# A change to a kernel

A Trainium2 kernel in raw Bass. Each change is traced through the code before it is run; then its result is given, and at the end why.

## The inputs

From the reference program:

~~~python
kernel_name = 'mk_flamingo_gated_d2_seqx_r4_f7d096'
~~~

The reference program's inputs, by name, type and shape:

~~~text
x: float32 [1, 2048, 256]
ctx_2048: float32 [1, 1601, 512]
mask_BxS2_if0: int32 [1, 1601]
mask_BxS2_ik0: int32 [1, 1601]
g_xattn: float32 [2]
g_ffn: float32 [2]
L0_xattn_W_in: float32 [256, 256]
L0_xattn_b_in: float32 [256]
L0_xattn_g_res: float32 [256]
L0_xattn_g_init: float32 [512]
L0_ffn_router_w: float32 [256, 8]
L0_ffn_router_b: float32 [8]
L0_ffn_w1: float32 [8, 256, 2048]
L0_ffn_w2: float32 [8, 1024, 256]
L1_xattn_b: float32 [1]
L1_ffn_rw1: float32 [256, 1024]
L1_ffn_rb1: float32 [1024]
L1_ffn_rw2: float32 [1024, 8]
L1_ffn_rb2: float32 [8]
L1_ffn_w1: float32 [8, 256, 1024]
L1_ffn_b1: float32 [8, 1024]
L1_ffn_w2: float32 [8, 1024, 256]
L1_ffn_b2: float32 [8, 256]
~~~

## The kernel

This version passes the check below. Parts that the changes do not touch are left out, as marked.

~~~python
from contextlib import ExitStack
import numpy as np
import concourse.bass as bass
from concourse import mybir
F32 = mybir.dt.float32
F32R = mybir.dt.float32r
I32 = mybir.dt.int32
U32 = mybir.dt.uint32
BF16 = mybir.dt.bfloat16
ALU = mybir.AluOpType
ACT = mybir.ActivationFunctionType
AX = mybir.AxisListType
P = 128
D = 256
T = 2048
NC = T // P
S2 = 1601
NK = 13
REM = S2 - 12 * P
E = 8
FF = 1024
NT0 = T // P + E - 1
NT1 = 2 * T // P + E - 1
EPS = 1e-5
MASKED = -1e30
BEYOND = -3e38
C_ID, C_L, C_L2, C_U, C_ONE = 0, 128, 256, 384, 512
C_SEG, C_IO8, C_IOT, C_TP, C_SEG16 = 640, 896, 904, 944, 960
C_PAD, C_LAST, C_UI, C_I128 = 1088, 1089, 1090, 1218
C_SEL = 1346
C_N = 1354
SMN = 3048
def constants():
    c = np.zeros((P, C_N), np.float32)
    dt = -np.log(-np.expm1(-0.001))
    a = np.exp(-dt)
    j = np.arange(P)
    gap = (j[None, :] - j[:, None]).astype(np.float64)
    c[:, C_ID:C_ID + P] = np.eye(P)
    c[:, C_L:C_L + P] = np.where(gap >= 0, np.power(a, np.maximum(gap, 0)), 0.0)
    c[:, C_L2:C_L2 + P] = np.power(a, np.minimum(gap + P, 60.0))
    c[:, C_U:C_U + P] = gap > 0
    c[:, C_ONE:C_ONE + P] = 1.0
    seg = np.ones((E, 32), np.float32)
    seg[:, 0] = 0.0
    c[:, C_SEG:C_SEG + E * 32] = seg.reshape(-1)
    c[:, C_SEG16:C_SEG16 + E * 16] = seg[:, :16].reshape(-1)
    c[:, C_IO8:C_IO8 + E] = np.arange(E)
    c[:, C_IOT:C_IOT + 40] = np.arange(40)
    c[:, C_TP:C_TP + NC] = np.arange(NC)[None, :] * P + j[:, None] + 1
    c[REM:, C_PAD] = BEYOND
    c[P - 1, C_LAST] = 1.0
    c[:, C_UI:C_UI + P] = gap >= 0
    c[:, C_I128:C_I128 + P] = j[None, :]
    c[:, C_SEL:C_SEL + E] = j[:, None] % 32 == np.arange(E)[None, :]
    return c
class Chain:
    def __init__(self, sem):
        self.sem, self.n = sem, 0
    def step(self, e, made):
        self.n += 1
        made.then_inc(self.sem, 1)
        e.wait_ge(self.sem, self.n)
def build(nc, cst, x, ctx_2048, plen, kmask, g_xattn, g_ffn, W_in, b_in, g_res, g_init, rw0, rb0, w01, w02,
          att_b, rw1, rb1, rw2, rb2, w11, w12, b12, out):
    es = ExitStack()
    with es:
        def sb(name, shape, dt=F32):
            return es.enter_context(nc.sbuf_tensor(name, shape, dt))[:, :]
        def sem(name):
            return es.enter_context(nc.semaphore(name))
        X = sb("X", [P, NC * D]).rearrange("p (c d) -> p c d", d=D)
        WS = [sb(f"WS{i}", [P, 6144]) for i in range(2)]
        KS = sb("KS", [P, E * NK * P], F32R).rearrange("p (h k) -> p h k", h=E)
        V = sb("V", [P, NK * D]).rearrange("p (c d) -> p c d", d=D)
        Z0 = sb("Z0", [P, 4096])
        Z1 = sb("Z1", [P, 4096])
        QS = [sb(f"QS{i}", [P, 2048], F32R).rearrange("p (h q) -> p h q", h=4) for i in range(2)]
        AK = [sb(f"AK{i}", [P, 1024], F32R).rearrange("p (h c) -> p h c", h=8) for i in range(2)]
        AU = [sb(f"AU{i}", [P, 512], F32R).rearrange("p (h c) -> p h c", h=4) for i in range(2)]
        MBH = sb("MBH", [P, 2 * NK], F32R)
        CT = sb("CT", [P, C_N])
        SM = sb("SM", [P, SMN])
        SI = sb("SI", [P, 168], I32)
        CK = Z1[:, 0:NK * D].rearrange("p (c d) -> p c d", d=D)
        PQ = es.enter_context(nc.psum_tensor("PQ", [P, 2048], F32))[:, :]
        PB = [PQ[:, 512 * i:512 * i + 512] for i in range(4)]
        PB += [es.enter_context(nc.psum_tensor(f"PB{i}", [P, 512], F32))[:, :] for i in range(4, 8)]
        def scratch(name, rows):
            return nc.dram_tensor(name, [rows, D], F32, kind="Internal").ap()
        dep_d, xn0, xn1, yd = (scratch(n, r) for n, r in (
            ("dep_d", NK * P), ("xn0", P + T), ("xn1", P + T), ("yd", P + T)))
        at = [0]
        def sm(n):
            at[0] += n
            assert at[0] <= SMN, at[0]
            return SM[:, at[0] - n:at[0]]
        ident, ones = CT[:, C_ID:C_ID + P], CT[:, C_ONE:C_ONE + P]
        gates, tg, attb, gres = sm(4), sm(4), sm(1), sm(2)
        rw0s, rb0s, rb1s, rb2s = sm(16), sm(8), sm(8), sm(8)
        ssk, ssv, rs, mb = sm(NK), sm(NK), sm(NK), sm(NK)
        st6, mv, rst, rst2, nh = sm(NC * 6), sm(NC * 2), sm(NC), sm(NC), sm(16)
        flag = sm(4)
        lg, la, OH = sm(NC * E), sm(NC * E), sm(2 * NC * E)
        inc, rk = sm(2 * NC * E), sm(2 * NC * E)
        m1, m2, pr, tt, pos = sm(NC), sm(NC), sm(2 * NC), sm(NC), sm(2 * NC)
        nti, bi, bas, far = sm(E), sm(E), sm(E), sm(E)
        tile, lane, tabp, row = sm(2 * NC), sm(2 * NC), sm(40), sm(2 * NC)
        mxx, sc7 = sm(40), sm(280)
        VW = V.rearrange("p c d -> p (c d)")
        plugi, posi, eidi, ntii, mski = SI[:, 0:16], SI[:, 16:48], SI[:, 48:88], SI[:, 88:96], SI[:, 96:109]
        tabi = SI[:, 128:168]
        leni, poi, poh = SI[:, 109:122], SI[:, 56:69], SI[:, 69:82]
        lenf, vv, hi, lo = sm(NK), sm(NK), sm(NK), sm(NK)
        hst, cn, wrp = sm(NC), sm(NC), sm(4)
        hoh = sm(NK * NC).rearrange("p (j c) -> p j c", c=NC)
        LOH = Z0[:, 2304:2304 + NK * P].rearrange("p (j q) -> p j q", q=P)
        iota128 = CT[:, C_I128:C_I128 + P]
        Win = Z0[:, 0:512].rearrange("p (k n) -> p k n", k=2)
        gIB, bIB = Z0[:, 512:768], Z0[:, 768:1024]
        U3 = [Z0[:, 1024 + 256 * i:1280 + 256 * i] for i in range(3)]
        DR = [Z0[:, 1792 + 256 * i:2048 + 256 * i] for i in range(2)]
        zero = Z1[:, 3584:3840]
        HIN = [WS[1][:, 256 * i:256 * i + 256] for i in range(4)]
        HT = [WS[1][:, 1024 + 256 * i:1280 + 256 * i] for i in range(4)]
        DG = [WS[1][:, 2048 + 256 * i:2304 + 256 * i] for i in range(4)]
        XN, XT = HIN, HT
        FXL = [Z0[:, 256 * i:256 * i + 256] for i in range(2)] + [Z1[:, 3328:3584], Z1[:, 3840:4096]]
        FXT = [Z0[:, 512 + 256 * i:768 + 256 * i] for i in range(2)]
        FS = [Z0[:, 1024 + 512 * i:1536 + 512 * i] for i in range(4)]
        FY = [Z0[:, 3072 + 256 * i:3328 + 256 * i] for i in range(2)]
        FB = [Z0[:, 3584 + 256 * i:3840 + 256 * i] for i in range(2)]
        RW1 = Z0[:, 0:2048].rearrange("p (k n) -> p k n", k=2)
        QT = [Z0[:, 2048 + 128 * i:2176 + 128 * i] for i in range(2)]
        REC, OT = Z0[:, 2304:2816], Z0[:, 2816:3328]
        MP = [Z0[:, 3328 + 16 * i:3344 + 16 * i] for i in range(2)]
        MX = Z0[:, 3360:3364]
        RT = Z0[:, 3368:3384]
        GR0 = [WS[1][:, 2048 + 256 * i:2304 + 256 * i] for i in range(NC)]
        PT = [Z1[:, 512 * i:512 * i + 512] for i in range(8)]
        PT += [WS[0][:, 2048 + 512 * i:2560 + 512 * i] for i in range(8)]
        ACC = [WS[i][:, 0:2048] for i in range(2)]
        PIECE = 402
        XR = [WS[1][:, 5120 + 256 * i:5376 + 256 * i] for i in range(4)]
        XG = [WS[1][:, o:o + 1024].rearrange("p (k q) -> p k q", k=2) for o in (2048, 3072, 4096, 0)]
        HR = [Z1[:, 512 * i:512 * i + 512] for i in range(8)]
        RW2 = VW[:, 2560:2816].rearrange("p (f e) -> p f e", e=32)
        LT = Z0[:, 2048:2560]
# ... lines 149 to 167 left out
        v_xn, t_xn, a_xt, t_lg = sem("v_xn"), sem("t_xn"), sem("a_xt"), sem("t_lg")
        v_la, a_ex, v_oh, t_rank, v_slot, t_tab, v_tab, v_eid = (
            [sem(f"{n}{l}") for l in range(2)] for n in ("v_la", "a_ex", "v_oh", "t_rank", "v_slot", "t_tab", "v_tab", "v_eid"))
        v_flag, t_flag, v_mbh, v_ka, t_ka = (sem(n) for n in ("v_flag", "t_flag", "v_mbh", "v_ka", "t_ka"))
        t_tr, a_tr, t_up, t_down, v_y = (
# ... lines 173 to 177 left out
            sem(n) for n in ("t_s", "a_p", "p_acc", "t_v", "a_ot", "a_rec", "t_rec", "v_rt", "t_ot", "v_ot", "v_x3"))
        t_xr, v_xr, v_xg, t_hr, a_hr, t_lm, v_lt, t_lt = (
            sem(n) for n in ("t_xr", "v_xr", "v_xg", "t_hr", "a_hr", "t_lm", "v_lt", "t_lt"))
        vc = Chain(sem("v_own"))
        pc = Chain(sem("p_own"))
        def slot_table(l):
            nt, cc = (NT0, NT1)[l], NC * (1 + l)
            lanes = WS[1][:, 4096 - cc * P:4096].rearrange("p (q n) -> p q n", n=P)
            hot = WS[1][:, 4096:4096 + cc * nt].rearrange("p (q t) -> p q t", t=nt)
            vals = (WS[1][:, 4608:4608 + 2 * cc * nt] if l == 0 else VW[:, 0:2 * cc * nt])
            return lanes, hot, vals.rearrange("p (q s t) -> p q s t", s=2, t=nt)
        bank_of = {}
        def landed(i, slots):
            return 16 * (i // slots + 1)
        def val_done(n, kc, hh):
            before = 80 * n + 4 * kc + 4 * max(0, (kc - 1) // 2)
            return before + hh + (5 if kc and kc % 2 == 0 else 1)
        def acc_done(n, kc, hh):
            return 24 * n + 4 * (max(kc, 1) // 2) + hh + 1
        def on_pool(kc):
            return kc == 0 or kc % 2 == 1
        def interleaved(maxima, scores, values, attended, turned_out, into_x, prepared):
            side = iter(())
# ... lines 201 to 226 left out
        def _(e):
            def turned(ring, key, ins, done):
                b = ring["banks"][ring["n"] % len(ring["banks"])]
                ring["n"] += 1
                bank_of[key] = b
                if ring["free"].get(b):
                    e.wait_ge(*ring["free"][b])
                ring["free"][b] = done
                for i, v in enumerate(ins):
                    t = e.transpose(PB[b][:, i * P:i * P + P], v, ident)
                return t
# ... lines 238 to 290 left out
                        e.wait_ge(v_x1, NC)
                    e.matmul(PB[6][:, b * E:b * E + E], XT[b % 4][:, 0:P], rw0s[:, 0:E], start=True, stop=False)
                    e.matmul(PB[6][:, b * E:b * E + E], XT[b % 4][:, P:2 * P], rw0s[:, E:2 * E], start=False,
                             stop=True).then_inc(t_lg, 1)
            def ranks(l):
                n = E * NC * (1 + l)
                e.wait_ge(v_oh[l], 1)
                e.matmul(PB[4][:, 0:n], CT[:, C_U:C_U + P], OH[:, 0:n], start=True, stop=True)
                e.matmul(PB[5][:, 0:n], ones, OH[:, 0:n], start=True, stop=True).then_inc(t_rank[l], 1)
            def tables(l):
                nt, cc = (NT0, NT1)[l], NC * (1 + l)
                lanes, _, vals = slot_table(l)
                for q in range(cc):
                    if q % 8 == 0:
                        e.wait_ge(v_slot[l], q // 8 + 1)
                    t = e.matmul(PB[6][:, 0:2 * nt], lanes[:, q, :], vals[:, q, :, :].rearrange("p s t -> p (s t)"),
                                 start=q == 0, stop=q == cc - 1)
                t.then_inc(t_tab[l], 1)
            ranks(0)
            tables(0)
            e.wait_ge(v_flag, 1)
            e.matmul(PB[4][0:1, 0:P], flag[:, 0:1], ident, start=True, stop=True).then_inc(t_flag, 1)
            e.wait_ge(v_flag, 2)
            e.matmul(PB[4][:, 0:1], CT[0:1, C_ONE:C_ONE + P], flag[0:1, 1:2], start=True, stop=True).then_inc(t_flag, 1)
            def experts(l, nt, ring, extra):
                up_n = 2 * FF if l == 0 else FF
                def turn_x(i):
                    e.wait_ge(d_xl[l][i % 4], landed(i, 4))
                    turned(ring, ("x", l, i), [FXL[i % 4][:, k * P:k * P + P] for k in range(2)],
                           (a_tr[l], ring["n"] + 1)).then_inc(t_tr[l], 1)
                    bank_of["xt", l, i] = ring["n"]
                def up(c):
# ... lines 323 to 329 left out
                    if l == 1 and c >= 4:
                        e.wait_ge(a_h, c - 3)
                    for part in range(2 - l):
                        bank = PB[2 * (c % 2) + part] if l == 0 else PB[c % 4]
                        for j in range(4):
                            o = part * FF + (4 * n + j) * P
                            for k in range(2):
                                t = e.matmul(bank[:, j * P:j * P + P], w[:, k, o:o + P], FXT[i % 2][:, k * P:k * P + P],
                                             start=k == 0, stop=k == 1)
                        t.then_inc(t_up[l], 1)
                def down(c):
                    i, n = divmod(c, 2)
                    w = WS[i % 2][:, 4096:6144].rearrange("p (c n) -> p c n", c=8)
                    y = PB[6 + i % 2][:, 0:D]
                    e.wait_ge((v_h, a_h)[l], c + 1)
                    if n == 0:
                        e.wait_ge(d_down[l][i % 2], landed(i, 2))
                        if i >= 2:
                            e.wait_ge(v_y[l], i - 1)
                    for j in range(4):
                        t = e.matmul(y, FS[c % 4][:, j * P:j * P + P], w[:, 4 * n + j, :],
                                     start=n == 0 and j == 0, stop=n == 1 and j == 3)
                    t.then_inc(t_down[l], 1)
                turn_x(0)
# ... lines 354 to 362 left out
            def keys(c):
                if c % 2 == 0 and 1 <= c // 2 <= NK:
                    k = c // 2 - 1
                    e.wait_ge(v_ka, k + 1)
                    for f in range(2):
                        t = turned(ring0, ("k", k, f), [AK[k % 2][:, 4 * f + h, :].bitcast(F32) for h in range(4)],
                                   (a_tr[0], ring0["n"] + 1))
                        t.then_inc(t_tr[0], 1)
                        bank_of["kt", k, f] = ring0["n"]
# ... lines 372 to 376 left out
                def turn_q(t4):
                    j = 4 * n + t4
                    e.wait_ge(p_q, j + 1)
                    turned(ring, ("q", j), [AK[j % 2][:, h, :].bitcast(F32) for h in range(4)],
                           (a_q, j + 1)).then_inc(t_q, 1)
                def turn_m(t4):
                    j = 4 * n + t4
                    e.wait_ge(v_m, j + 1)
                    turned(ring, ("m", j), [AU[j % 2][:, h, :].bitcast(F32) for h in range(4)],
                           (a_m, j + 1)).then_inc(t_m, 1)
# ... lines 387 to 408 left out
            def scores(n, kc, hh):
                g = 52 * n + 4 * kc + hh
                if kc == 0 and hh == 0:
                    e.wait_ge(a_m, 4 * n + 4)
                if g >= 3:
                    e.wait_ge(a_p, g - 2)
                e.matmul(PB[g % 3], KS[:, 4 * (n % 2) + hh, kc * P:kc * P + P], QS[n % 2][:, hh, :],
                         start=True, stop=True).then_inc(t_s, 1)
            def summed(n, kc, start, stop, src):
                for hh in range(4):
                    e.matmul(PB[7][32 * hh:32 * hh + 32, :], ones[:, 0:32], src(hh), start=start, stop=stop,
                             tile_position=(0, 32 * hh)).then_inc(t_v, 1)
# ... lines 421 to 437 left out
            def turned_out(n):
                e.wait_ge(a_rec, n + 1)
                for j in range(4):
                    t = e.transpose(PB[7][:, j * P:j * P + P], REC[:, j * P:j * P + P], ident)
                t.then_inc(t_rec, 1)
                e.wait_ge(a_ot, n + 1)
                turned(ring, ("o", n), [OT[:, j * P:j * P + P] for j in range(4)], (v_ot, n + 1)).then_inc(t_ot, 1)
            for _ in maxima(0):
                pass
            def prepared(c):
                e.wait_ge(v_xr, c + 1)
                turned(ring, ("xr", c), [XR[c % 4][:, k * P:k * P + P] for k in range(2)],
                       (v_xg, c + 1)).then_inc(t_xr, 1)
            interleaved(maxima, scores, values, lambda n: None, turned_out, lambda n, part: None, prepared)
            def hidden(m):
                g, f = divmod(m, 8)
                if f == 0:
                    e.wait_ge(v_xg, 4 * g + 4)
                if m == 0:
                    e.wait_ge(d_rw1, 16)
                    e.wait_ge(a_p, 416)
                if m >= 3:
                    e.wait_ge(a_hr, m - 2)
                for k in range(2):
                    t = e.matmul(PB[m % 3], RW1[:, k, f * P:f * P + P], XG[g][:, k, :], start=k == 0, stop=k == 1)
                t.then_inc(t_hr, 1)
            def partial_logits(h):
                g, half = divmod(h, 2)
                e.wait_ge(a_hr, 4 * h + 4)
                if h == 0:
                    e.wait_ge(d_rw2, 16)
                    e.wait_ge(a_ot, 8)
                if half == 0 and g:
                    e.wait_ge(v_lt, g)
                for j in range(4):
                    t = e.matmul(PB[6][32 * j:32 * j + 32, :], RW2[:, 4 * half + j, :], HR[(4 * h + j) % 8],
                                 start=half == 0, stop=half == 1, tile_position=(0, 32 * j))
                t.then_inc(t_lm, 1)
            def logits_of(g):
                e.wait_ge(v_lt, g + 1)
                if g == 0:
                    e.wait_ge(v_rt, 8)
                for t4 in range(4):
                    c = 4 * g + t4
                    t = e.matmul(PB[7][:, c * E:c * E + E], LT[:, t4 * P:t4 * P + P], CT[:, C_SEL:C_SEL + E], start=True,
                                 stop=True)
                t.then_inc(t_lt, 1)
# ... lines 485 to 500 left out
        def _(e):
            def stats(c):
                vc.step(e, e.bn_stats(st6[:, 6 * c:6 * c + 6], X[:, c, :]))
                e.bn_aggr(mv[:, 2 * c:2 * c + 2], st6[:, 6 * c:6 * c + 6]).then_inc(vc.sem, 1)
                vc.n += 1
            def inv_std(a=0, b=NC):
                e.wait_ge(vc.sem, vc.n)
                e.tensor_scalar(rst[:, a:b], var[:, a:b], EPS, None, ALU.add).then_inc(v_pw, 1)
# ... lines 509 to 527 left out
            e.tensor_tensor(LOH, lo.unsqueeze(2).broadcast_to([P, NK, P]),
                            iota128.unsqueeze(1).broadcast_to([P, NK, P]), ALU.is_equal).then_inc(v_loh, 1)
            e.wait_ge(t_plg, 2)
            e.tensor_copy(hst, PB[3][:, 0:NC]).then_inc(v_hst, 1)
# ... lines 532 to 543 left out
            vc.step(e, e.tensor_scalar(tt, tt, 0.0, None, ALU.max))
            e.tensor_copy(plugi, tt).then_inc(v_plug, 1)
            e.wait_ge(d_ctx, 80)
            e.wait_ge(a_ss, 2 * NK)
# ... lines 548 to 551 left out
            def evac_dep(c):
                e.wait_ge(t_dep, c + 1)
                if c >= 2:
                    e.wait_ge(d_dep[c % 2], landed(c - 2, 2))
                e.tensor_tensor(DR[c % 2], PB[6 + c % 2][:, 0:D], bIB, ALU.add).then_inc(v_dep, 1)
# ... lines 557 to 593 left out
            def route(l, rb, nt, logits):
                picks = 1 + l
                cc = NC * picks
                n = E * cc
                l3, a3 = (v.rearrange("p (c e) -> p c e", e=E) for v in (lg, la))
                iota = CT[:, C_IO8:C_IO8 + E].unsqueeze(1).broadcast_to([P, NC, E])
                oh = OH[:, 0:n].rearrange("p (e c) -> p c e", e=E)
                def pick(k, m, done=None):
                    vc.step(e, e.tensor_reduce(m, l3, AX.X, ALU.max))
                    vc.step(e, e.tensor_tensor(a3, l3, m.unsqueeze(2).broadcast_to([P, NC, E]), ALU.is_lt))
                    vc.step(e, e.scalar_tensor_tensor(a3, a3, 100.0, iota, ALU.mult, ALU.add))
                    vc.step(e, e.tensor_reduce(tt, a3, AX.X, ALU.min))
                    vc.step(e, e.tensor_tensor(oh[:, k * NC:(k + 1) * NC, :], iota,
                                               tt.unsqueeze(2).broadcast_to([P, NC, E]), ALU.is_equal))
                vc.step(e, e.tensor_tensor(l3, logits, rb.unsqueeze(1).broadcast_to([P, NC, E]), ALU.add))
                pick(0, m1)
                if picks == 1:
                    e.tensor_tensor(a3, l3, m1.unsqueeze(2).broadcast_to([P, NC, E]), ALU.subtract).then_inc(v_la[l], 1)
                    e.wait_ge(a_ex[l], 1)
                    vc.step(e, e.tensor_reduce(pr[:, 0:NC], a3, AX.X, ALU.add))
                    vc.step(e, e.reciprocal(pr[:, 0:NC], pr[:, 0:NC]))
                else:
                    vc.step(e, e.scalar_tensor_tensor(l3, oh[:, 0:NC, :], -3.0e38, l3, ALU.mult, ALU.add))
                    pick(1, m2)
                    e.tensor_tensor(tt, m2, m1, ALU.subtract).then_inc(v_la[l], 1)
                    e.wait_ge(a_ex[l], 1)
                    vc.step(e, e.tensor_scalar(m1, tt, 1.0, None, ALU.add))
                    vc.step(e, e.reciprocal(pr[:, 0:NC], m1))
                    vc.step(e, e.tensor_tensor(pr[:, NC:2 * NC], pr[:, 0:NC], tt, ALU.mult))
                e.tensor_scalar(pr[:, 0:cc], pr[:, 0:cc], tg[:, 2 + l:3 + l], None, ALU.mult).then_inc(v_oh[l], 1)
                e.wait_ge(t_rank[l], 1)
                seg = CT[:, C_SEG:C_SEG + n] if picks == 2 else CT[:, C_SEG16:C_SEG16 + n]
                vc.step(e, e.tensor_tensor_scan(inc[:, 0:n], seg, PB[5][:, 0:n], 0.0, ALU.mult, ALU.add))
                vc.step(e, e.tensor_tensor(rk[:, 0:n], inc[:, 0:n], PB[5][:, 0:n], ALU.subtract))
                vc.step(e, e.tensor_tensor(rk[:, 0:n], rk[:, 0:n], PB[4][:, 0:n], ALU.add))
                last = inc[:, 0:n].rearrange("p (e c) -> p e c", e=E)[:, :, cc - 1]
                vc.step(e, e.tensor_scalar(ntii, last, float(P - 1), None, ALU.add))
                vc.step(e, e.tensor_single_scalar(ntii, ntii, 7, ALU.arith_shift_right))
                vc.step(e, e.tensor_scalar(nti, ntii, 1.0, -1.0, ALU.max, ALU.add))
                vc.step(e, e.tensor_tensor_scan(bi, ones[:, 0:E], nti, 0.0, ALU.mult, ALU.add))
                vc.step(e, e.tensor_tensor(bas, bi, nti, ALU.subtract))
                vc.step(e, e.tensor_scalar(bas, bas, float(P), float(7 * P), ALU.mult, ALU.add))
                vc.step(e, e.scalar_tensor_tensor(far, CT[:, C_IO8:C_IO8 + E], float(P), bas, ALU.mult, ALU.subtract))
                r3 = rk[:, 0:n].rearrange("p (e c) -> p e c", e=E)
                i3 = inc[:, 0:n].rearrange("p (e c) -> p e c", e=E)
                vc.step(e, e.scalar_tensor_tensor(i3, r3, float(P), far.unsqueeze(2).broadcast_to([P, E, cc]), ALU.is_lt,
                                                  ALU.mult))
                vc.step(e, e.tensor_tensor(r3, r3, bas.unsqueeze(2).broadcast_to([P, E, cc]), ALU.add))
                vc.step(e, e.tensor_tensor(rk[:, 0:n], rk[:, 0:n], inc[:, 0:n], ALU.add))
                vc.step(e, e.tensor_tensor(rk[:, 0:n], rk[:, 0:n], OH[:, 0:n], ALU.mult))
                vc.step(e, e.tensor_reduce(pos[:, 0:cc], rk[:, 0:n].rearrange("p (e c) -> p c e", e=E), AX.X, ALU.add))
                vc.step(e, e.tensor_copy(posi[:, 0:cc], pos[:, 0:cc]))
                vc.step(e, e.tensor_single_scalar(posi[:, 0:cc], posi[:, 0:cc], 7, ALU.arith_shift_right))
                vc.step(e, e.tensor_copy(tile[:, 0:cc], posi[:, 0:cc]))
                vc.step(e, e.scalar_tensor_tensor(lane[:, 0:cc], tile[:, 0:cc], -float(P), pos[:, 0:cc], ALU.mult, ALU.add))
                lanes, hot, vals = slot_table(l)
                if l == 1:
                    for i in range(4):
                        e.wait_ge(d_xn[1][i], landed(NC - 1, 4))
                vc.step(e, e.tensor_tensor(hot, CT[:, C_IOT:C_IOT + nt].unsqueeze(1).broadcast_to([P, cc, nt]),
                                           tile[:, 0:cc].unsqueeze(2).broadcast_to([P, cc, nt]), ALU.is_equal))
                for k in range(picks):
                    vc.step(e, e.tensor_tensor(row[:, k * NC:(k + 1) * NC], CT[:, C_TP:C_TP + NC],
                                               lane[:, k * NC:(k + 1) * NC], ALU.subtract))
                e.scalar_tensor_tensor(vals[:, :, 0, :], row[:, 0:cc].unsqueeze(2).broadcast_to([P, cc, nt]),
                                       float(P - 1), hot, ALU.add, ALU.mult)
                e.tensor_tensor(vals[:, :, 1, :], hot, pr[:, 0:cc].unsqueeze(2).broadcast_to([P, cc, nt]), ALU.mult)
                for q in range(0, cc, 8):
                    e.tensor_tensor(lanes[:, q:q + 8, :], iota128.unsqueeze(1).broadcast_to([P, 8, P]),
                                    lane[:, q:q + 8].unsqueeze(2).broadcast_to([P, 8, P]), ALU.is_equal).then_inc(v_slot[l], 1)
                nd = nt - E
                b7 = sc7[:, 0:nd * 7].rearrange("p (t e) -> p t e", e=7)
                vc.step(e, e.tensor_tensor(b7, CT[:, C_IOT:C_IOT + nd].unsqueeze(2).broadcast_to([P, nd, 7]),
                                           bi[:, 0:7].unsqueeze(1).broadcast_to([P, nd, 7]), ALU.is_ge))
                vc.step(e, e.tensor_reduce(mxx[:, 0:nd], b7, AX.X, ALU.add))
                e.tensor_copy(eidi[:, E:nt], mxx[:, 0:nd]).then_inc(v_eid[l], 1)
                e.wait_ge(t_tab[l], 1)
                e.tensor_scalar(tabi[:, 0:nt], PB[6][:, 0:nt], CT[:, C_TP:C_TP + 1], -1.0, ALU.add,
                                ALU.add).then_inc(v_tab[l], 1)
                e.tensor_copy(tabp[:, 0:nt], PB[6][:, nt:2 * nt]).then_inc(v_tab[l], 1)
            inv_std()
            e.wait_ge(p_pw, 4)
            for c in range(NC):
                if c >= 4:
                    e.wait_ge(t_xn, c - 3)
                    e.wait_ge(d_xn[0][c % 4], landed(c - 4, 4))
                e.tensor_scalar(XN[c % 4], X[:, c, :], mean[:, c:c + 1], rst[:, c:c + 1], ALU.subtract,
                                ALU.mult).then_inc(v_xn, 1)
            e.wait_ge(t_lg, NC)
            route(0, rb0s, NT0, PB[6][:, 0:NC * E].rearrange("p (c e) -> p c e", e=E))
            vc.step(e, e.tensor_scalar(mb[:, 0:NK], mski, -MASKED, MASKED, ALU.mult, ALU.add))
            vc.step(e, e.tensor_scalar(mb[:, 0:NK], mb[:, 0:NK], attb[:, 0:1], None, ALU.add))
            vc.step(e, e.tensor_tensor(mb[:, 12:13], mb[:, 12:13], CT[:, C_PAD:C_PAD + 1], ALU.add))
            vc.step(e, e.tensor_copy(MBH[:, 0:NK], mb))
            vc.step(e, e.tensor_tensor(MBH[:, NK:2 * NK], mb, MBH[:, 0:NK].bitcast(F32), ALU.subtract))
            vc.step(e, e.tensor_copy(ssk, mski))
            e.tensor_reduce(flag[:, 0:1], ssk, AX.X, ALU.max).then_inc(v_flag, 1)
# ... lines 691 to 695 left out
            def experts(l, nt, extra):
                def gated(c):
                    h = FS[c % 4]
                    e.wait_ge(t_up[l], 2 * c + 2)
                    e.wait_ge(a_silu, c + 1)
                    e.tensor_tensor(h, h, PB[2 * (c % 2) + 1], ALU.mult).then_inc(v_h, 1)
                def out_row(i):
                    y = PB[6 + i % 2][:, 0:D]
                    e.wait_ge(t_down[l], 2 * i + 2)
                    if i >= 2:
                        e.wait_ge(d_y[l][i % 2], landed(i - 2, 2))
                    if l == 0:
                        e.tensor_scalar(FY[i % 2], y, tabp[:, i:i + 1], None, ALU.mult).then_inc(v_y[l], 1)
                    else:
                        e.wait_ge(d_bias[i % 2], landed(i, 2))
                        vc.step(e, e.tensor_tensor(FY[i % 2], y, FB[i % 2], ALU.add))
                        e.tensor_scalar(FY[i % 2], FY[i % 2], tabp[:, i:i + 1], None, ALU.mult).then_inc(v_y[l], 1)
                for c in range(2 * nt + 1):
                    if c < 2 * nt and l == 0:
# ... lines 715 to 718 left out
            def keys(c):
                if c % 2 == 1 and c // 2 < NK:
# ... lines 721 to 733 left out
                    e.wait_ge(vc.sem, vc.n)
                    e.tensor_tensor(a[:, :, 64:96], k3, a[:, :, 0:32].bitcast(F32), ALU.subtract).then_inc(v_ka, 1)
            experts(0, NT0, keys)
            def added(c):
                e.wait_ge(d_yd[c // 4], 16)
                e.tensor_tensor(X[:, c, :], X[:, c, :], GR0[c], ALU.add).then_inc(v_x2, 1)
                e.wait_ge(v_x2, c + 1)
                stats(c)
            def query_norms(a, b):
                e.tensor_scalar(rst2[:, a:b], rst[:, a:b], flag[:, 2:3], None, ALU.mult).then_inc(v_qn, 1)
            def split(j):
                au = AU[j % 2]
                mp = MP[j % 2].rearrange("p (h s) -> p h s", s=4)
                e.wait_ge(v_pc, 16 * j + 16)
                if j >= 2:
                    e.wait_ge(t_m, j - 1)
                e.tensor_reduce(MX, mp, AX.X, ALU.max)
                vc.step(e, e.tensor_reduce(au[:, :, 97:98], mp, AX.X, ALU.max))
                e.tensor_tensor(au[:, :, 99:100], MX.unsqueeze(2), au[:, :, 97:98].bitcast(F32),
                                ALU.subtract).then_inc(v_m, 1)
            def maxima(n):
                yield
# ... lines 756 to 769 left out
            def rest_of_x(piece):
                if piece % 3 == 0 and piece < 36:
                    added(4 + piece // 3)
                if piece == 36:
                    inv_std(4, NC)
                if piece == 43:
                    e.wait_ge(p_pw, 6)
                    query_norms(4, NC)
            def into_x(n, part):
                qg, hf = divmod(n, 2)
                v = X[:, 4 * qg:4 * qg + 4, hf * P:hf * P + P]
# ... lines 781 to 783 left out
                elif part == 1:
                    e.wait_ge(t_ot, n + 1)
                    e.wait_ge(v_rt, n + 1)
                    e.tensor_tensor(OT.rearrange("p (g d) -> p g d", d=32),
                                    PB[bank_of["o", n]].rearrange("p (g d) -> p g d", d=32),
                                    RT.unsqueeze(2).broadcast_to([P, 16, 32]), ALU.mult).then_inc(v_ot, 1)
                elif part == 2:
                    e.wait_ge(v_ot, n + 1)
# ... lines 792 to 803 left out
            def normed(c):
                if c == 0:
                    e.wait_ge(p_pw, 7)
                if c == 12:
                    e.wait_ge(p_pw, 8)
                if c >= 4:
                    e.wait_ge(t_xr, c - 3)
                    e.wait_ge(d_xn[1][c % 4], landed(c - 4, 4))
                e.tensor_scalar(XR[c % 4], X[:, c, :], mean[:, c:c + 1], rst[:, c:c + 1], ALU.subtract,
                                ALU.mult).then_inc(v_xr, 1)
            def grouped(c):
                e.wait_ge(t_xr, c + 1)
                e.tensor_copy(XG[c // 4][:, :, c % 4 * P:c % 4 * P + P],
                              PB[bank_of["xr", c]][:, 0:D].rearrange("p (k q) -> p k q", k=2)).then_inc(v_xg, 1)
            def prepared(c):
                if c == 0:
                    inv_std(0, 12)
                    normed(0)
                if c < 11:
                    normed(c + 1)
                grouped(c)
# ... lines 825 to 829 left out
            def partial(g):
                e.wait_ge(t_lm, 2 * g + 2)
                if g:
                    e.wait_ge(t_lt, g)
                e.tensor_copy(LT, PB[6]).then_inc(v_lt, 1)
# ... lines 835 to 845 left out
        def _(e):
            e.dma_start(CT, cst).then_inc(d_cst, 16)
            e.dma_start(CK[:, 0:12, :], ctx_2048[0:12 * P, 0:D].rearrange("(c p) d -> p c d", p=P)).then_inc(d_ctx, 16)
            e.wait_ge(v_pad, 2)
# ... lines 850 to 855 left out
            for l, buf in ((0, xn0), (1, xn1)):
                e.dma_start(buf[0:P, :], zero).then_inc(d_zero[l], 16)
            e.activation(tg, gates, ACT.Tanh).then_inc(a_tg, 1)
            e.wait_ge(d_ctx, 80)
            for c in range(NK):
# ... lines 861 to 875 left out
            def experts(l, nt, extra):
                def turn_x(i):
                    e.wait_ge(t_tr[l], bank_of["xt", l, i])
                    if i >= 2:
                        e.wait_ge(t_up[l], (2 - l) * 2 * (i - 1))
                    e.activation(FXT[i % 2], PB[bank_of["x", l, i]][:, 0:D], ACT.Copy).then_inc(a_tr[l], 1)
                def gated(c):
                    i, n = divmod(c, 2)
                    e.wait_ge(t_up[l], 2 * c + 1 if l == 0 else c + 1)
                    if c >= 4:
                        e.wait_ge(t_down[l], c - 3)
# ... lines 887 to 901 left out
            def keys(c):
                if c % 2 == 0 and 1 <= c // 2 <= NK:
                    k = c // 2 - 1
                    for f in range(2):
                        e.wait_ge(t_tr[0], bank_of["kt", k, f])
                        e.activation(KS[:, 4 * f:4 * f + 4, k * P:k * P + P],
                                     PB[bank_of["k", k, f]].rearrange("p (h k) -> p h k", h=4),
                                     ACT.Copy).then_inc(a_tr[0], 1)
# ... lines 910 to 912 left out
                def turn_q(t4):
                    j = 4 * n + t4
                    e.wait_ge(t_q, j + 1)
                    if n >= 2 and t4 == 0:
                        e.wait_ge(t_s, 52 * (n - 1))
                    e.activation(q[:, :, t4 * P:t4 * P + P], PB[bank_of["q", j]].rearrange("p (h k) -> p h k", h=4),
                                 ACT.Copy).then_inc(a_q, 1)
                def turn_m(t4):
                    j = 4 * n + t4
                    e.wait_ge(t_m, j + 1)
                    e.activation(q[96:128, :, t4 * P:t4 * P + P],
                                 PB[bank_of["m", j]][96:128, :].rearrange("p (h k) -> p h k", h=4),
                                 ACT.Copy).then_inc(a_m, 1)
# ... lines 926 to 935 left out
            def scores(n, kc, hh):
                g = 52 * n + 4 * kc + hh
                e.wait_ge(t_s, g + 1)
                if g >= 16:
                    m, rest = divmod(g - 16, 52)
                    k, h = divmod(rest, 4)
                    e.wait_ge(t_v, val_done(m, k, h))
                    if on_pool(k):
                        e.wait_ge(p_acc, acc_done(m, k, h))
                e.activation(PT[g % 16], PB[g % 3], ACT.Exp).then_inc(a_p, 1)
            def attended(n):
                e.wait_ge(t_v, 80 * n + 80)
                if n:
                    e.wait_ge(v_x3, n)
                e.activation(OT, PB[6], ACT.Copy).then_inc(a_ot, 1)
                e.activation(REC, PB[7], ACT.Copy).then_inc(a_rec, 1)
# ... lines 952 to 960 left out
            e.wait_ge(v_la[1], 1)
            e.activation(tt, tt, ACT.Exp).then_inc(a_ex[1], 1)
            experts(1, NT1, lambda c: None)
        @block.gpsimd
        def _(e):
# ... lines 966 to 978 left out
            def power(v, n):
                e.wait_ge(v_pw, n)
                e.tensor_tensor(v, v, nh[:, 0:v.shape[1]], ALU.pow).then_inc(p_pw, 1)
# ... lines 982 to 993 left out
            def experts(l, nt, xn, into, **add):
                def fetch(i):
                    if i >= 4:
                        e.wait_ge(t_tr[l], bank_of["xt", l, i - 4])
                    e.indirect_dma_start(FXL[i % 4], None, xn, bass.IndirectOffsetOnAxis(
                        ap=tabi[:, i:i + 1].bitcast(U32), axis=0)).then_inc(d_xl[l][i % 4], 16)
                def give(i):
                    e.wait_ge(v_y[l], i + 1)
                    if i:
                        e.wait_ge(d_y[l][(i - 1) % 2], landed(i - 1, 2))
                    e.indirect_dma_start(into, bass.IndirectOffsetOnAxis(ap=tabi[:, i:i + 1].bitcast(U32), axis=0),
                                         FY[i % 2], None, **add).then_inc(d_y[l][i % 2], 16)
                e.wait_ge(v_tab[l], 2)
                for z in d_zero:
                    e.wait_ge(z, 16)
                for i in range(4):
                    e.wait_ge(d_xn[l][i], landed(NC - 1, 4))
                for i in range(4):
                    fetch(i)
                for i in range(nt):
                    give(i)
                    if i + 4 < nt:
                        fetch(i + 4)
            experts(0, NT0, xn0, yd)
            def queries(j):
                n, t4 = divmod(j, 4)
# ... lines 1020 to 1022 left out
                q3 = qt.rearrange("p (h d) -> p h d", h=4)
                e.wait_ge(v_qn, 2 if qg else 1)
                if j < 2:
                    e.wait_ge(t_tr[0], bank_of["kt", NK - 1, 1])
# ... lines 1027 to 1033 left out
                pc.step(e, e.tensor_copy(a[:, 0:4, 0:32], q3))
                e.tensor_tensor(a[:, 0:4, 32:64], q3, a[:, 0:4, 0:32].bitcast(F32), ALU.subtract).then_inc(p_q, 1)
            power(rst[:, 0:4], 5)
            for j in range(6):
                queries(j)
            def maxima(n):
                yield
                for t4 in range(4):
                    for i in range(16):
                        if n == 1 and t4 == 2 and i == 5:
                            power(rst[:, 4:NC], 6)
                        if i == (12 if n == 1 and t4 == 2 else 6) and 4 * n + t4 + 2 < 32:
                            queries(4 * n + t4 + 2)
                        yield
# ... lines 1048 to 1066 left out
            for i in range(2):
                e.wait_ge(d_y[1][i], landed(NT1 - 1 - (NT1 - 1 - i) % 2, 2))
        @block.sync
        def _(e):
# ... lines 1071 to 1087 left out
            def experts(l, nt, w_up, w_down, free):
                up_n = 4 * FF if l == 0 else 2 * FF + 8
                regs = {}
                def row(i, n):
                    return bass.ds(regs[i] * n, n) if i >= E else slice(i * n, i * n + n)
                def load_up(i):
                    if i >= 2:
                        e.wait_ge(t_up[l], (2 - l) * 2 * (i - 1))
                        if l == 1:
                            e.wait_ge(a_h, 2 * (i - 1))
                    if i >= E:
                        if i == E:
                            e.wait_ge(v_eid[l], 1)
                        regs[i] = e.value_load(eidi[0:1, i:i + 1], min_val=0, max_val=E - 1)
                    e.dma_start(WS[i % 2][:, 0:up_n], w_up[row(i, P), :]).then_inc(d_up[l][i % 2], 16)
                def load_down(i):
                    if i >= 2:
                        e.wait_ge(t_down[l], 2 * (i - 2) + 2)
                    e.dma_start(WS[i % 2][:, 4096:6144], w_down[row(i, P), :]).then_inc(d_down[l][i % 2], 16)
                    if l == 1:
                        if i >= 2:
                            e.wait_ge(v_y[l], i - 1)
                        e.dma_start(FB[i % 2], b12[row(i, 1), :].partition_broadcast(P)).then_inc(d_bias[i % 2], 16)
                for i in range(2):
                    free(i)
# ... lines 1113 to 1124 left out
            def free0(i):
                if i == 1:
                    e.wait_ge(t_tab[0], 1)
                    e.wait_ge(d_xl[0][0], 16)
                    for k in range(4):
                        e.wait_ge(d_xn[0][k], landed(NC - 1, 4))
            experts(0, NT0, w01, w02, free0)
            for i in range(2):
                e.wait_ge(d_y[0][i], landed(NT0 - 1 - (NT0 - 1 - i) % 2, 2))
            for g in range(4):
                e.dma_start(WS[1][:, 2048 + 1024 * g:3072 + 1024 * g].rearrange("p (c d) -> p c d", d=D),
                            yd[P + 512 * g:P + 512 * g + 512, :].rearrange("(c p) d -> p c d", p=P)).then_inc(d_yd[g], 16)
            e.wait_ge(t_down[0], 2 * NT0)
            e.dma_start(RW1, rw1.rearrange("(k p) n -> p k n", p=P)).then_inc(d_rw1, 16)
            def finished(g):
                e.wait_ge(v_x3, 2 * g + 2)
                e.dma_start(out[P + 512 * g:P + 512 * g + 512, :].rearrange("(c p) d -> p c d", p=P),
                            X[:, 4 * g:4 * g + 4, :]).then_inc(d_res, 16)
            def stored(a, b):
                for c in range(a, b):
                    e.wait_ge(v_xr, c + 1)
                    e.dma_start(xn1[(c + 1) * P:(c + 2) * P, :], XR[c % 4]).then_inc(d_xn[1][c % 4], 16)
# ... lines 1147 to 1151 left out
            def free1(i):
                if i == 1:
                    stored(12, NC)
                    finished(3)
                    e.wait_ge(t_tab[1], 1)
                    e.wait_ge(d_xl[1][0], 16)
            experts(1, NT1, w11, w12, free1)
            e.wait_ge(d_res, 64)
            for i in range(2):
                e.wait_ge(d_y[1][i], landed(NT1 - 1 - (NT1 - 1 - i) % 2, 2))
def kernel(x, ctx_2048, mask_BxS2_if0, mask_BxS2_ik0, g_xattn, g_ffn, L0_xattn_W_in, L0_xattn_b_in, L0_xattn_g_res,
           L0_xattn_g_init, L0_ffn_router_w, L0_ffn_router_b, L0_ffn_w1, L0_ffn_w2, L1_xattn_b, L1_ffn_rw1,
# ... lines 1164 to 1166 left out
    def arr(a, *shape):
        return np.ascontiguousarray(np.asarray(a).reshape(shape))
    def by_partition(a, n):
        a = np.asarray(a).reshape(-1)
        r = np.zeros(n * P, a.dtype)
        r[:a.size] = a
        return np.ascontiguousarray(r.reshape(n, P).T)
    def blocks(w, k):
        w = np.asarray(w)
        return np.ascontiguousarray(w.reshape(E, k, P, -1).transpose(0, 2, 1, 3).reshape(E * P, -1))
# ... lines 1177 to 1204 left out
    for name, a in ins.items():
        arrays["in_" + name] = a
        args[name] = nc.dram_tensor("in_" + name, a.shape, mybir.dt.from_np(a.dtype), kind="ExternalInput").ap()
    out = nc.dram_tensor("out_0", (P + T, D), F32, kind="ExternalOutput").ap()
# ... lines 1209 to 1212 left out
~~~

## The check

Each version is built for the chip and then run in the instruction-level simulator with its race detector on. The run must end, and the outputs must be finite and agree with the reference within bounds. A version can fail by a data race, a semaphore race, a deadlock, NaN or inf, wrong values, a read of memory that it has not written, or a refusal by the build. The simulator fills memory that was never written with NaN and refuses most reads of bytes that still belong to an earlier tile. The race detector takes semaphore waits and drains, with what follows from them, as order. Queue order serves between TensorE's matmuls and transposes, except in the row-tile case below; on another engine it does not order a compute instruction's write after an earlier compute instruction's read, whatever the distance. It also counts as data races, when nothing orders them, two engines on one PSUM bank and 32-partition quadrant, reads included; two matmuls from different row tiles of one tiling mode into one bank and quadrant; and two Pool instructions in which different Q7 cores both read or both write the same 16 partitions, the cores being counted from each operand's start partition. A wait on an engine's compute instruction covers its earlier compute instructions. Most reads of SBUF or PSUM bytes last written under another tensor's name are refused, padding included.

## Change 1, to the kernel above

~~~diff
--- before.py
+++ after.py
@@ -108,6 +108,8 @@
         tile, lane, tabp, row = sm(2 * NC), sm(2 * NC), sm(40), sm(2 * NC)
         mxx, sc7 = sm(40), sm(280)
         VW = V.rearrange("p c d -> p (c d)")
+        KSW = KS.rearrange("p h k -> p (h k)")
+        prh, prl = KSW[:, 8192:8192 + 2 * NC], WS[1][:, 5632:5632 + 2 * NC]
         plugi, posi, eidi, ntii, mski = SI[:, 0:16], SI[:, 16:48], SI[:, 48:88], SI[:, 88:96], SI[:, 96:109]
         tabi = SI[:, 128:168]
         leni, poi, poh = SI[:, 109:122], SI[:, 56:69], SI[:, 69:82]
@@ -181,11 +183,11 @@
         vc = Chain(sem("v_own"))
         pc = Chain(sem("p_own"))
         def slot_table(l):
-            nt, cc = (NT0, NT1)[l], NC * (1 + l)
-            lanes = WS[1][:, 4096 - cc * P:4096].rearrange("p (q n) -> p q n", n=P)
-            hot = WS[1][:, 4096:4096 + cc * nt].rearrange("p (q t) -> p q t", t=nt)
-            vals = (WS[1][:, 4608:4608 + 2 * cc * nt] if l == 0 else VW[:, 0:2 * cc * nt])
-            return lanes, hot, vals.rearrange("p (q s t) -> p q s t", s=2, t=nt)
+            n, cc = (NT0, NT1)[l] + 1, NC * (1 + l)
+            lanes = KSW[:, 0:cc * P].rearrange("p (q n) -> p q n", n=P)
+            hot = WS[1][:, 4096:4096 + cc * n].rearrange("p (q t) -> p q t", t=n)
+            vals = KSW[:, 4096:4096 + 3 * cc * n].rearrange("p (q s t) -> p q s t", s=3, t=n)
+            return lanes, hot, vals
         bank_of = {}
         def landed(i, slots):
             return 16 * (i // slots + 1)
@@ -294,7 +296,7 @@
                              stop=True).then_inc(t_lg, 1)
             def ranks(l):
                 n = E * NC * (1 + l)
-                e.wait_ge(v_oh[l], 1)
+                e.wait_ge(v_oh[l], 1 + l)
                 e.matmul(PB[4][:, 0:n], CT[:, C_U:C_U + P], OH[:, 0:n], start=True, stop=True)
                 e.matmul(PB[5][:, 0:n], ones, OH[:, 0:n], start=True, stop=True).then_inc(t_rank[l], 1)
             def tables(l):
@@ -303,7 +305,7 @@
                 for q in range(cc):
                     if q % 8 == 0:
                         e.wait_ge(v_slot[l], q // 8 + 1)
-                    t = e.matmul(PB[6][:, 0:2 * nt], lanes[:, q, :], vals[:, q, :, :].rearrange("p s t -> p (s t)"),
+                    t = e.matmul(PB[6][:, 0:3 * nt + 3], lanes[:, q, :], vals[:, q, :, :].rearrange("p s t -> p (s t)"),
                                  start=q == 0, stop=q == cc - 1)
                 t.then_inc(t_tab[l], 1)
             ranks(0)
@@ -603,8 +605,9 @@
                     vc.step(e, e.tensor_tensor(a3, l3, m.unsqueeze(2).broadcast_to([P, NC, E]), ALU.is_lt))
                     vc.step(e, e.scalar_tensor_tensor(a3, a3, 100.0, iota, ALU.mult, ALU.add))
                     vc.step(e, e.tensor_reduce(tt, a3, AX.X, ALU.min))
-                    vc.step(e, e.tensor_tensor(oh[:, k * NC:(k + 1) * NC, :], iota,
-                                               tt.unsqueeze(2).broadcast_to([P, NC, E]), ALU.is_equal))
+                    e.tensor_tensor(oh[:, k * NC:(k + 1) * NC, :], iota,
+                                    tt.unsqueeze(2).broadcast_to([P, NC, E]), ALU.is_equal).then_inc(v_oh[l], 1)
+                    e.wait_ge(v_oh[l], k + 1)
                 vc.step(e, e.tensor_tensor(l3, logits, rb.unsqueeze(1).broadcast_to([P, NC, E]), ALU.add))
                 pick(0, m1)
                 if picks == 1:
@@ -620,7 +623,9 @@
                     vc.step(e, e.tensor_scalar(m1, tt, 1.0, None, ALU.add))
                     vc.step(e, e.reciprocal(pr[:, 0:NC], m1))
                     vc.step(e, e.tensor_tensor(pr[:, NC:2 * NC], pr[:, 0:NC], tt, ALU.mult))
-                e.tensor_scalar(pr[:, 0:cc], pr[:, 0:cc], tg[:, 2 + l:3 + l], None, ALU.mult).then_inc(v_oh[l], 1)
+                vc.step(e, e.tensor_scalar(pr[:, 0:cc], pr[:, 0:cc], tg[:, 2 + l:3 + l], None, ALU.mult))
+                vc.step(e, e.tensor_copy(prh[:, 0:cc], pr[:, 0:cc]))
+                e.tensor_tensor(prl[:, 0:cc], pr[:, 0:cc], prh[:, 0:cc].bitcast(F32), ALU.subtract)
                 e.wait_ge(t_rank[l], 1)
                 seg = CT[:, C_SEG:C_SEG + n] if picks == 2 else CT[:, C_SEG16:C_SEG16 + n]
                 vc.step(e, e.tensor_tensor_scan(inc[:, 0:n], seg, PB[5][:, 0:n], 0.0, ALU.mult, ALU.add))
@@ -650,17 +655,21 @@
                 if l == 1:
                     for i in range(4):
                         e.wait_ge(d_xn[1][i], landed(NC - 1, 4))
-                vc.step(e, e.tensor_tensor(hot, CT[:, C_IOT:C_IOT + nt].unsqueeze(1).broadcast_to([P, cc, nt]),
-                                           tile[:, 0:cc].unsqueeze(2).broadcast_to([P, cc, nt]), ALU.is_equal))
                 for k in range(picks):
                     vc.step(e, e.tensor_tensor(row[:, k * NC:(k + 1) * NC], CT[:, C_TP:C_TP + NC],
                                                lane[:, k * NC:(k + 1) * NC], ALU.subtract))
-                e.scalar_tensor_tensor(vals[:, :, 0, :], row[:, 0:cc].unsqueeze(2).broadcast_to([P, cc, nt]),
-                                       float(P - 1), hot, ALU.add, ALU.mult)
-                e.tensor_tensor(vals[:, :, 1, :], hot, pr[:, 0:cc].unsqueeze(2).broadcast_to([P, cc, nt]), ALU.mult)
                 for q in range(0, cc, 8):
-                    e.tensor_tensor(lanes[:, q:q + 8, :], iota128.unsqueeze(1).broadcast_to([P, 8, P]),
-                                    lane[:, q:q + 8].unsqueeze(2).broadcast_to([P, 8, P]), ALU.is_equal).then_inc(v_slot[l], 1)
+                    part = slice(q, q + 8)
+                    wide = [P, 8, nt + 1]
+                    vc.step(e, e.tensor_tensor(hot[:, part, :], CT[:, C_IOT:C_IOT + nt + 1].unsqueeze(1).broadcast_to(wide),
+                                               tile[:, part].unsqueeze(2).broadcast_to(wide), ALU.is_equal))
+                    e.scalar_tensor_tensor(vals[:, part, 0, :], row[:, part].unsqueeze(2).broadcast_to(wide),
+                                           float(P - 1), hot[:, part, :], ALU.add, ALU.mult)
+                    for k, half in ((1, prh.bitcast(F32)), (2, prl)):
+                        e.tensor_tensor(vals[:, part, k, :], hot[:, part, :],
+                                        half[:, part].unsqueeze(2).broadcast_to(wide), ALU.mult)
+                    e.tensor_tensor(lanes[:, part, :], iota128.unsqueeze(1).broadcast_to([P, 8, P]),
+                                    lane[:, part].unsqueeze(2).broadcast_to([P, 8, P]), ALU.is_equal).then_inc(v_slot[l], 1)
                 nd = nt - E
                 b7 = sc7[:, 0:nd * 7].rearrange("p (t e) -> p t e", e=7)
                 vc.step(e, e.tensor_tensor(b7, CT[:, C_IOT:C_IOT + nd].unsqueeze(2).broadcast_to([P, nd, 7]),
@@ -670,7 +679,8 @@
                 e.wait_ge(t_tab[l], 1)
                 e.tensor_scalar(tabi[:, 0:nt], PB[6][:, 0:nt], CT[:, C_TP:C_TP + 1], -1.0, ALU.add,
                                 ALU.add).then_inc(v_tab[l], 1)
-                e.tensor_copy(tabp[:, 0:nt], PB[6][:, nt:2 * nt]).then_inc(v_tab[l], 1)
+                vc.step(e, e.tensor_copy(tabp[:, 0:nt], PB[6][:, nt + 1:2 * nt + 1]))
+                e.tensor_tensor(tabp[:, 0:nt], PB[6][:, 2 * nt + 2:3 * nt + 2], tabp[:, 0:nt], ALU.add).then_inc(v_tab[l], 1)
             inv_std()
             e.wait_ge(p_pw, 4)
             for c in range(NC):
@@ -1003,7 +1013,7 @@
                         e.wait_ge(d_y[l][(i - 1) % 2], landed(i - 1, 2))
                     e.indirect_dma_start(into, bass.IndirectOffsetOnAxis(ap=tabi[:, i:i + 1].bitcast(U32), axis=0),
                                          FY[i % 2], None, **add).then_inc(d_y[l][i % 2], 16)
-                e.wait_ge(v_tab[l], 2)
+                e.wait_ge(v_tab[l], 1)
                 for z in d_zero:
                     e.wait_ge(z, 16)
                 for i in range(4):
~~~

### Trace

1. The hunks in order.
 - Names: `KSW` is a flat F32R view of KS, 8·13·128 = 13312 columns. `prh` is KSW 8192:8224 and `prl` is WS[1] 5632:5664.
 - `slot_table`: lanes and vals move into KS, hot stays in WS[1], and there are three planes of nt+1 columns.
 - `ranks`: waits `v_oh[l]` for 1+l.
 - `tables`: output is PB[6][:, 0:3nt+3].
 - `pick`: its last op now increments `v_oh[l]`.
 - `route`: `pr` becomes a chained step, then `prh` and `prl` are written.
 - Slot loop: built per eight q, with `hot` inside the loop.
 - `tabp`: copy plus add, both reading PB[6].
 - Pool `experts`: waits `v_tab[l]` for 1 instead of 2.

2. Do the new views fit? For l=0, n=24 and cc=16: lanes 0:2048, vals 4096:5248, hot 4096:4480. For l=1, n=40 and cc=32: lanes 0:4096, vals 4096:7936, hot 4096:5376. `prh` starts at 8192, so nothing overlaps inside KS. The iota slice for l=1 is C_IOT:C_IOT+40, exactly its 40 columns. PB[6] receives 72 or 120 columns, inside the 512 of one bank. Column nt of `hot` compares with a tile number that is never nt, so it is zero. All fit.

3. Is F32R legal here, and exact enough? Both matmul operands are now F32R views written through F32R outputs, as `AK` and `MBH` already are. `prl` is plain F32 and is rounded when multiplied into vals. The gate is carried as two halves and added back. The index plane holds up to 2048 + 127 = 2175, which needs 12 significant bits; the Trainium skill does not say how many F32R keeps. The code's two-way split of `mb` and of the gate fits about 12 bits each. This stays a small open risk.

4. `v_oh`: for l=0 one pick gives 1 and `ranks(0)` waits 1. For l=1 the picks give 1 then 2; the vector waits `k + 1`, TensorE waits 2. All increments come from one engine, in order, and the pr increment is gone. `ranks(1)` then reads complete one-hot planes while later vector ops only read `oh`. Counts agree.

5. KS reuse. In layer 0, TensorE runs `tables(0)` before the key transposes, and ACT's KS writes wait `t_tr[0]` from those later transposes; matmuls complete in order. The vector reads of `prh` precede the `v_slot[0]` increments that TensorE awaited. In layer 1, route follows the logits matmuls, which TensorE issues after all `scores`, so KS is no longer read when `prh` and lanes are written. Whole KS tiles are rewritten by `keys`, so no stale slot-table value is read. This is closed by that order.

6. `prl` for l=0: WS[1] 5632:5648, written without its own wait, but the following `vc.step` scan waits on a later vector increment and covers it before the multiplies read it. The weight load into WS[1] waits `t_tab[0]` in `free0(1)`, after every `v_slot[0]`. Closed.

7. `prl` for l=1: WS[1] 5632:5664. XR[i] is WS[1] from 5120+256·i, so XR[2] is 5632:5888. The same bytes hold the normalised chunk 14, because 14 % 4 = 2. Question: has the DMA that reads chunk 14 finished? On sync, `stored(12, NC)` inside `free1(1)` issues `dma_start(xn1[...], XR[c % 4])` with `then_inc(d_xn[1][c % 4], 16)`.
 - The vector's last such wait in `normed` is at c=14, for `landed(10, 4)` = 48, which covers chunk 10. Chunk 14 needs landed(15,4) = 64.
 - The waits for 64 on all four semaphores are in `route`: `if l == 1: for i in range(4): e.wait_ge(d_xn[1][i], landed(NC - 1, 4))`. They stand after the position arithmetic.
 - The `prl` subtract stands before them, even before `e.wait_ge(t_rank[l], 1)`.
 - What precedes it: t_lt-side logits, `a_ex[1]` and the picks. These descend from transposes of XR, not from the store DMA. The sync DMA needs only `v_xr` ≥ 15.
 So the vector write to XR[2]'s first 32 columns is unordered with the DMA's read. The old layout put only `hot` on XR bytes (4096+32·39 = 5344, reaching XR[0]), and that came after the waits. Lines 825-829 and 835-845 are left out; the printed waits give no cover.

8. Slot loop: `hot[part]` is stepped and waited, vals and lanes follow, and the lanes op increments `v_slot[l]`; TensorE waits q//8+1, giving 2 increments for l=0 and 4 for l=1. A wait on the lanes increment covers the earlier vals writes on the same engine. `row` is stepped before the loop. Sound. In this loop the layer-1 `hot` writes follow the d_xn waits.

9. `v_tab` lowered to 1: Pool fetches read only `tabi`, written by the first increment, so the gather addresses are safe. Does anything else rest on 2? `tabp` reads PB[6] in two vector ops after `v_tab` 1; expert `down(0)` writes PB[6+0].
 - Layer 0: `down` waits `v_h`, a vector increment after `tabp`, so it is ordered.
 - Layer 1: `down` waits `a_h` ≥ 1, and for i < 2 no `v_y`. The chain behind it is ACT after `t_up`, `t_tr`, `d_xl`, the Pool fetch, and then `v_tab[1]` ≥ 1. The vector's two reads of PB[6][:, 40:79] and [:, 80:119] are not in that chain.
 Thus the TensorE write into PB[6] at tile 0 and the vector reads of the same bank are unordered by any printed semaphore. The gather makes a real overlap improbable, but the detector takes waits as order. The skill's PSUM page states that two engines on one bank and quadrant must be kept apart by semaphores. ACT's part of `gated` is partly left out, so an extra wait there cannot be excluded.

10. `tabp` add: one input PB[6], the other SBUF, so only one PSUM tensor, which is legal. The copy is stepped first, so the in-place add reads landed data.

11. Weighing: steps 7 and 9 are both unordered accesses in layer 1; step 7 is met first, since `prl` is written before the table. Neither blocks progress, and no build refusal or deadlock appears. The forecast is a data race, first on WS[1] 5632:5664 between the vector's `prl` write and the store of XR[2], with the PB[6] read against `down(0)` behind it.

Verdict before the run: it fails with a data race (chance of passing: 7 in 100).

### Result

The version failed with a data race.

~~~text
RaceCondition: Single-core race (core 0)
WRITE(WS1) without proper synchronization with prior op READ(WS1) that updates d_xn12 to 64, but this WRITE only waited on d_xn12 >= 48. The prior op is SDMA packets on HWDGE queue of SP (qSPDynamicHW) engines 0,1,2,3,4,5,6,7,8,9,10,11,12,13,14,15 (#117 on engine 0).
Prior Instruction I-13904 :  SP DMACopy wait:S[v_xr]>=15 out=[dt.float32@xn1_set+491520:[[256, 128], [1, 256]]] in=[dt.float32@WS1_set+5632:[[6144, 128], [1, 256]]] queue=qSPDynamicHW mode=Copy oob_is_err=True cce_op=AluOpType.bypass single_packet=False ant_dge_precooked=True  update:S[d_xn12]+=16
Current Instruction I-8912 : DVE TensorTensor wait:S[v_own]>=267 out=[dt.float32@WS1_set+5632:[[6144, 128], [1, 32]]] in=[dt.float32@SM_set+1339:[[3048, 128], [1, 32]], dt.float32@KS_set+8192:[[13312, 128], [1, 32]]] op=AluOpType.subtract 
~~~

## Trying a fix

Step 7 found this: I-8912 is the layer-1 `prl` subtract, columns 5632:5664, and I-13904 the chunk-14 store from XR[2]; the write knew only 48 of 64. `prl` moves beside `prh`. Step 9's PB[6] overlap is mended by a wait in `down`.

~~~diff
--- before.py
+++ after.py
@@ -110,5 +110,5 @@
         VW = V.rearrange("p c d -> p (c d)")
         KSW = KS.rearrange("p h k -> p (h k)")
-        prh, prl = KSW[:, 8192:8192 + 2 * NC], WS[1][:, 5632:5632 + 2 * NC]
+        prh, prl = KSW[:, 8192:8192 + 2 * NC], KSW[:, 8224:8224 + 2 * NC]
         plugi, posi, eidi, ntii, mski = SI[:, 0:16], SI[:, 16:48], SI[:, 48:88], SI[:, 88:96], SI[:, 96:109]
         tabi = SI[:, 128:168]
@@ -345,4 +345,6 @@
                     y = PB[6 + i % 2][:, 0:D]
                     e.wait_ge((v_h, a_h)[l], c + 1)
+                    if c == 0:
+                        e.wait_ge(v_tab[l], 2)
                     if n == 0:
                         e.wait_ge(d_down[l][i % 2], landed(i, 2))
@@ -666,5 +668,5 @@
                     e.scalar_tensor_tensor(vals[:, part, 0, :], row[:, part].unsqueeze(2).broadcast_to(wide),
                                            float(P - 1), hot[:, part, :], ALU.add, ALU.mult)
-                    for k, half in ((1, prh.bitcast(F32)), (2, prl)):
+                    for k, half in ((1, prh.bitcast(F32)), (2, prl.bitcast(F32))):
                         e.tensor_tensor(vals[:, part, k, :], hot[:, part, :],
                                         half[:, part].unsqueeze(2).broadcast_to(wide), ALU.mult)
~~~

KS 8224:8256 lies past `vals` (7936) and `prh` (8224), and shares the order that protects `prh`. Its F32R output only brings forward the rounding that `vals` applies. `down` now follows both `tabp` reads, while Pool still gathers after `v_tab` 1; the vector reaches the second increment without `down`, so no deadlock follows. The F32R width of the index plane and left-out bank choices remain risks. Chance of passing: 83 in 100.

The patched version passed the check.

The pass confirms both mends together; neither was run alone, and the patched version was not run on a chip. `prl` now lies in KS 8224:8256, which no DMA in the printed lines touches, so this is a cure. Pool still gathers after `v_tab` 1. The wait in `down` holds back `down`'s first write to PB[6] in layer 1 and what TensorE issues after it; in layer 0 `v_h` already implied it, so there it repeats order. No printed place needs the same mend.

## Why change 1 failed

The rule that decides is in the check's statement: the vector's write is ordered after the DMA's read only by a wait, made by the vector or reaching it through other waits. Here a wait for the store's full completion count serves; one for less does not. The router logits and the picks order the write after transposes of XR, not after the store; the wait on `t_rank` stands only after the write.

In the kernel before the change, layer 1's `hot` also lay on XR bytes (4096:5344, into `XR[0]`), but the waits for `landed(NC - 1, 4)` preceded it.

A chip could be harmed: the DMA page of the Trainium skill gives only the completion semaphore as order, so 32 columns of chunk 14 in `xn1` could carry gate remainders (not run).

The trace in hindsight. Step 7 decided it, and its numbers hold. The result settles its doubt about the omitted lines: they held no covering wait.

Step 9's second fault was not reached in the failing run. It rests partly on the left-out part of `gated`, as the step says. The patched version does not have it: `if c == 0:` with `e.wait_ge(v_tab[l], 2)` in `down` puts `down`'s first write to PB[6] after both `tabp` reads. No run had that fault alone, so whether the wait was needed is not shown.

Step 5 leans on code that is partly left out: `keys`, and the body of `interleaved`, to which `scores` is passed. The patched version leans on the same order for `prl` as well, and its pass agrees with that. Step 3's doubt about F32R precision is answered by the patched version, which keeps the split, for the simulator only.

To carry over. When a new small buffer is placed on reused SBUF columns, list the DMAs and the instructions of every engine, the writing one included, that read or write those columns before it, and check that the new write is ordered after each of them. For a DMA a wait for its full completion count, direct or through another engine's wait, does this, and it must stand before the new write rather than later in the same function.
